# A change to a kernel

A Trainium2 kernel in raw Bass. Each change is traced through the code before it is run; then its result is given, and at the end why.

## The kernel

This version passes the check below. Parts that the changes do not touch are left out, as marked.

~~~python
from contextlib import ExitStack
import numpy as np
import concourse.bass as bass
from concourse import mybir
dt = mybir.dt
F32, F16, BF16, F8 = dt.float32, dt.float16, dt.bfloat16, dt.float8e4
I32, U16, U8 = dt.int32, dt.uint16, dt.uint8
ALU = mybir.AluOpType
ACT = mybir.ActivationFunctionType
# ... lines 10 to 20 stand in the diff
class Tally:
    def __init__(self, handle):
        self.handle, self.n = handle, 0
    def up(self):
        self.n += 1
        return 1
def build_program(nc, x, src, dst, et, g_w, g_ih, g_hh, g_bih, g_bhh, c_w0, c_b0, c_w1, c_b1,
                  r_w, r_self, m_win, m_bin, m_rw, m_rb, m_ww, m_wb, m_w1, m_b1, m_w2, m_b2,
                  m_cw, m_cb, m_wout, m_bout, out):
    N, D = x.shape
    E = src.shape[0]
    NT = -(-N // P)
# ... lines 33 to 61 stand in the diff
    NE = NWK + NSG
    FB = m_w1.shape[3] // P
    GROUPS = [slice(i, min(i + LT, NT)) for i in range(0, NT, LT)]
    NGR = len(GROUPS)
    vec, act, pool, pe, sp = nc.vector, nc.scalar, nc.gpsimd, nc.tensor, nc.sync
    top = ExitStack()
    made = []
    def sem(name, ctx=top):
        return ctx.enter_context(nc.semaphore(name))
    def sbuf(ctx, name, shape, dtype):
        made.append(name)
        return ctx.enter_context(nc.sbuf_tensor(f"{name}_{len(made)}", shape, dtype))
    def barrier():
        nc.all_engine_barrier()
# ... lines 76 to 80 left out
        ts = tiles_of(ch)
        return P if len(ts) > 1 else rows_of(ts[0][0]), ts[0][0], len(ts)
    def chunk_of(i):
        return max(k for k in range(NCH) if CUT[k] <= i * P)
    def node_rows(ap):
        return ap[0:FULL, :].rearrange("(i p) f -> p i f", p=P), ap[FULL:N, :]
    steps = Tally(sem("dve_steps"))
# ... lines 88 to 96 stand in the diff
    sdv = sd.rearrange("(i p) n -> p i n", p=P)
    deg_row = nc.dram_tensor("deg_row", (N,), F32).ap()
# ... lines 99 to 105 stand in the diff
    ones_f = sbuf(top, "ones_f", [P, P], F32)
    flag = sbuf(top, "flag", [1, 1], I32)
    xn = sbuf(top, "x_nodes", [P, NT, D], F32)
    x_in, windows_in = sem("x_in"), sem("windows_in")
# ... lines 110 to 411 stand in the diff
        sp_counts()
        barrier()
        pool.sem_clear(range(dst_in.num, strip_out[1].num + 1))
        barrier()
    ln_centered, ln_squared, ln_varied, ln_rooted = sem("ln_centered"), sem("ln_squared"), sem("ln_varied"), sem("ln_rooted")
    ln_scaled, ln_high, ln_low, rows_turned, rows_kept = sem("ln_scaled"), sem("ln_high"), sem("ln_low"), sem("rows_turned"), sem("rows_kept")
    ln_stages = {"n": 0, "split": 0, "rows": 0}
    class Norm:
        def __init__(self, ctx, hn, h16=None, residual=False):
# ... lines 421 to 423 left out
            self.base, self.split = ln_stages["n"], ln_stages["split"]
            ln_stages["n"] += NGR
            ln_stages["split"] += NGR if h16 is not None else 0
        def at(self, g):
            return self.base + g + 1
# ... lines 429 to 432 left out
        def wide(self, g, k):
            s = GROUPS[g]
            return self.st[:, k, s, None].to_broadcast([P, s.stop - s.start, D])
        def dve(self, among=()):
            hn, st, h16 = self.hn, self.st, self.h16
            for x_ in range(NGR + 3):
                if x_ in among:
                    among[x_]()
                if x_ < NGR:
                    s = GROUPS[x_]
                    vec.tensor_reduce(st[:, 0, s], xn[:, s, :], axis=AX.X, op=ALU.add).then_inc(steps.handle, steps.up())
# ... lines 444 to 446 left out
                    vec.tensor_tensor(hn[:, s, :], xn[:, s, :], self.wide(x_, 0), ALU.subtract).then_inc(ln_centered, 1)
                if 0 <= x_ - 1 < NGR:
                    s = GROUPS[x_ - 1]
                    vec.wait_ge(ln_squared, self.at(x_ - 1))
                    vec.tensor_reduce(st[:, 1, s], self.square(x_ - 1), axis=AX.X, op=ALU.add).then_inc(steps.handle, steps.up())
# ... lines 452 to 459 left out
                if 0 <= x_ - 3 < NGR:
                    g = x_ - 3
                    s = GROUPS[g]
                    if h16 is not None:
                        vec.wait_ge(ln_high, self.split_at(g))
                        vec.scalar_tensor_tensor(h16[:, 1, s, :], hn[:, s, :], FIXED, h16[:, 0, s, :], ALU.mult, ALU.subtract).then_inc(ln_low, 1)
                    if self.residual:
                        vec.wait_ge(ln_scaled, self.at(g))
                        vec.tensor_tensor(xn[:, s, :], xn[:, s, :], hn[:, s, :], ALU.add).then_inc(steps.handle, steps.up())
        def act(self):
            for x_ in range(NGR + 2):
# ... lines 471 to 477 left out
                if 0 <= x_ - 2 < NGR and self.h16 is not None:
                    s = GROUPS[x_ - 2]
                    act.wait_ge(ln_scaled, self.at(x_ - 2))
                    act.activation(self.h16[:, 0, s, :], self.hn[:, s, :], ACT.Copy, scale=FIXED).then_inc(ln_high, 1)
# ... lines 482 to 484 left out
    class Rows:
        def __init__(self, norm, ht):
            self.norm, self.ht, self.base = norm, ht, ln_stages["rows"]
            ln_stages["rows"] += NGR
        def last(self):
            return self.base + NGR
        def pe(self):
            for g, s in enumerate(GROUPS):
                pe.wait_ge(ln_scaled, self.norm.at(g))
                if g >= 2:
                    pe.wait_ge(rows_kept, self.base + g - 1)
                at = 0
                for i in range(s.start, s.stop):
                    r_ = rows_of(i)
                    m = pe.transpose(bank[6 + g % 2][:, at:at + r_], self.norm.hn[0:r_, i, :], ident[0:r_, 0:r_])
                    at += r_
                m.then_inc(rows_turned, 1)
        def act(self):
            for g, s in enumerate(GROUPS):
                n_ = min(s.stop * P, N) - s.start * P
                act.wait_ge(rows_turned, self.base + g + 1)
                act.activation(self.ht[:, s.start * P:s.start * P + n_], bank[6 + g % 2][:, 0:n_], ACT.Copy).then_inc(rows_kept, 1)
    def power_scale(m, sc_, inv_, work):
        vec.tensor_scalar(work, m, 1e-15, None, ALU.max).then_inc(steps.handle, steps.up())
        settle()
        vec.tensor_scalar(work.bitcast(I32), work.bitcast(I32), 0x7F800000, None, ALU.bitwise_and).then_inc(steps.handle, steps.up())
        settle()
        vec.tensor_scalar(sc_.bitcast(I32), work.bitcast(I32), -1.0, float((127 + 14 + 127) << 23), ALU.mult, ALU.add).then_inc(steps.handle, steps.up())
        vec.tensor_scalar(inv_.bitcast(I32), work.bitcast(I32), float(14 << 23), None, ALU.subtract).then_inc(steps.handle, steps.up())
        settle()
    def pe_turn_to_nodes(bk, of, ch):
        for i, k in tiles_of(ch):
            m = pe.transpose(bank[bk][:, k * P:k * P + P], of[:, k * P:k * P + P], ident[:])
        return m
    deg_in, inv_out = sem("deg_in"), sem("inv_out")
    deg_rooted = sem("deg_rooted")
    def degrees():
        with ExitStack() as c:
            nd = sbuf(c, "nd", [EP, 3, N // EP], F32)
            def sp_degrees():
                sp.dma_start(nd[:, 0, :], deg_row.rearrange("(p c) -> p c", p=EP)).then_inc(deg_in, 16)
# ... lines 526 to 551 left out
    class Symmetric:
# ... lines 553 to 572 left out
        def pe_step(self, also=None):
            if self.pe_at == 2 * NPIECE:
                return
            n, half = self.pe_at // 2, self.pe_at % 2
# ... lines 577 to 588 left out
        def pe_bank_free(self, bk):
            last = self.pe_at - 1 if (self.pe_at - 1) % 2 == bk - 6 else self.pe_at - 2
            if last >= 0:
                pe.wait_ge(sym_added, last + 1)
        def dve_step(self):
            if self.dve_at == 2 * NPIECE:
                return
            n, half = self.dve_at // 2, self.dve_at % 2
# ... lines 597 to 609 left out
    def block_gru(sym):
# ... lines 611 to 614 left out
        with ExitStack() as c:
# ... lines 616 to 627 left out
            def pe_gru():
# ... lines 629 to 636 left out
                def other(bk):
# ... lines 638 to 768 left out
            def dve_gru():
# ... lines 770 to 793 left out
                def finish(l, ci):
# ... lines 795 to 801 left out
                    else:
                        hi, lo = (h16[(l + 1) % 2][0:r_, part, i0:i0 + n_, :] for part in range(2))
# ... lines 804 to 834 left out
    c_in, c_summed, c_summed_kept, c_mixed, c_mixed_kept = (sem("c_" + n) for n in ("in", "summed", "summed_kept", "mixed", "mixed_kept"))
    c_scaled, c_again, c_turned, c_high, c_low = (sem("c_" + n) for n in ("scaled", "again", "turned", "high", "low"))
    c_summed2, c_summed2_kept, c_looped, c_mixed2, c_biased, c_turned2, c_added = (
        sem("c_" + n) for n in ("summed2", "summed2_kept", "looped", "mixed2", "biased", "turned2", "added"))
    def block_gcn():
        AHEAD = 2
        with ExitStack() as c:
# ... lines 842 to 848 left out
            sc = sbuf(c, "c_sc", [P, 4], F32)
# ... lines 850 to 934 left out
            def dve_gcn():
# ... lines 936 to 956 left out
                for ci in range(NCH):
                    r_, i0, n_ = chunk_rows(CH[ci])
                    hi, lo = (h16[0:r_, part, i0:i0 + n_, :] for part in range(2))
# ... lines 960 to 996 left out
    def block_relations(part):
# ... lines 998 to 1000 left out
        UNITS = [(ch, h) for ch in CR for h in range(2)]
        PIECES_R = [(u, p0) for u in range(len(UNITS)) for p0 in range(0, NT, PT)]
# ... lines 1003 to 1005 left out
        with ExitStack() as c:
# ... lines 1007 to 1031 left out
            def sp_relations():
# ... lines 1033 to 1036 left out
                def fetch(n):
                    if n >= len(PIECES_R):
                        return
                    u, p0 = PIECES_R[n]
# ... lines 1041 to 1058 left out
            def pe_relations():
# ... lines 1060 to 1104 left out
                for n, (u, p0) in enumerate(PIECES_R):
                    (c_, cw), h = UNITS[u]
                    pair = bank_pair(u)
# ... lines 1108 to 1126 left out
            def act_relations():
                def unit_kept(u):
                    cw, pair = UNITS[u][0][1], bank_pair(u)
# ... lines 1130 to 1142 left out
            def dve_relations():
                def spread(n):
                    if n >= len(PIECES_R):
                        return
                    u, p0 = PIECES_R[n]
# ... lines 1148 to 1164 left out
                def behind(u, k):
# ... lines 1166 to 1188 left out
                    if 2 <= k < 2 + nt:
                        i, t = ts[k - 2]
                        done = tiles_before[u] + t
# ... lines 1192 to 1237 left out
    def block_experts(part):
# ... lines 1239 to 1242 left out
        with ExitStack() as c:
# ... lines 1244 to 1250 left out
            sc = sbuf(c, "m_sc", [P, 4], F32)
# ... lines 1252 to 1257 left out
            with ExitStack() as c0:
# ... lines 1259 to 1263 left out
                def pool_inputs():
                    pool.iota(prio[:], pattern=[[-1, NE]], base=NE, channel_multiplier=0,
                              allow_small_or_imprecise_dtypes=True).then_inc(prio_made, 1)
# ... lines 1267 to 1326 left out
            with ExitStack() as c0:
# ... lines 1328 to 1334 left out
                PNO = {p_: k for k, p_ in enumerate(ORDER)}
# ... lines 1336 to 1367 left out
                def sp_layer(l):
                    for k, (n_, e) in enumerate(ORDER):
# ... lines 1370 to 1375 left out
                        else:
                            w_, nb = (m_w1, KB) if n_ == "w1" else (m_w2, FB)
# ... lines 1378 to 1828 left out
                        vec.scalar_tensor_tensor(e_[o][:], e_["et"][:], float(NP), e_[k][:], ALU.mult, ALU.add).then_inc(steps.handle, steps.up())
# ... lines 1830 to 2370 left out
        steps.n = steps_at_branch
# ... lines 2372 to 2392 left out
~~~

## The check

Each version is built for the chip and then run in the instruction-level simulator with its race detector on. The run must end, and the outputs must be finite and agree with the reference within bounds. A version can fail by a data race, a semaphore race, a deadlock, NaN or inf, wrong values, a read of memory that it has not written, or a refusal by the build. The simulator fills memory that was never written with NaN and refuses most reads of bytes that still belong to an earlier tile.

## Change 1, to the kernel above

~~~diff
--- before.py
+++ after.py
@@ -10,11 +10,12 @@
 AX = mybir.AxisListType
 P = 128
 BANK = 512
-WN = 5
-SLOTS = 2
-ALIGN = 32
-GW = 8
-COUNT_SCALE = 0.25
+WN = 2
+ALIGN = 16
+HALO = 112
+UW = 6
+GU = 6
+COUNT_SCALE = 32.0
 EPS = 1e-5
 FIXED = 4096.0
 LT = 4
@@ -33,29 +34,31 @@
     NP = NT * P
     TAIL = N - (NT - 1) * P
     FULL = (NT - 1) * P
-    NW = -(-N // WN)
-    NG = -(-NW // GW)
-    NWP = NG * GW
-    NC = NWP * WN
-    U = SLOTS * GW
-    WB = -(-NWP // P)
+    GW = UW * GU
+    NU = -(-N // (WN * UW))
+    NG = -(-NU // GU)
+    NC = NU * UW * WN
+    WB = -(-NG * GW // P)
+    NWP = WB * P
     WCOL = WN * NT
-    SLOTN = SLOTS * P
-    STRIP = 4
+    HC = 2 * WCOL
+    STRIP = 2
     SW = STRIP * GW * WN
     NSTR = -(-NG // STRIP)
-    assert NSTR * SW == NP and 4 * WCOL <= BANK
+    assert NC <= NP and NG % STRIP == 0 and 2 * (WCOL + HC) <= BANK
     NREL = r_w.shape[0]
     NCH = -(-NP // BANK)
     CUT = [P * (NT * k // NCH + (NT * k % NCH > 0)) for k in range(NCH + 1)]
     CH = [(a, min(b, N) - a) for a, b in zip(CUT, CUT[1:])]
+    ER = P
     EP = 125
     EC = E // EP
-    LG = EC // ALIGN
-    assert EC % ALIGN == 0 and D == P and NREL == 8
     NLG = E // ALIGN
-    TROWS = -(-(NLG + 1) // 64) * 64
-    EPAD = TROWS * ALIGN + SLOTN - E
+    LG = -(-NLG // ER)
+    LGE = LG + LG % 2
+    EW = LG * ALIGN
+    EROWS, EREST = E // EW, E % EW
+    assert E % ALIGN == 0 and EROWS == ER - 1 and EREST >= HALO and ALIGN + HALO == P and D == P and NREL == 8 and N < 4096
     NLAY, H = m_rw.shape[0], m_win.shape[1]
     KB = H // P
     NWK, NSG = m_ww.shape[1], m_w1.shape[1]
@@ -88,9 +91,7 @@
     mark = {}
     def settle():
         vec.wait_ge(steps.handle, steps.n)
-    epk = nc.dram_tensor("edge_words", (E + EPAD,), I32).ap()
-    last_dram = nc.dram_tensor("last_dst", (NLG,), I32).ap()
-    tbl = nc.dram_tensor("slot_table", (TROWS, SLOTN), I32).ap()
+    tbl = nc.dram_tensor("slot_table", (ER * LG, P), I32).ap()
     pd = nc.dram_tensor("packed_counts", (NP, NP), I32).ap()
     sd = nc.dram_tensor("packed_sym", (NP, NP), I32).ap()
     pdv = pd.rearrange("(i p) n -> p i n", p=P)
@@ -99,7 +100,8 @@
     dinv_row = nc.dram_tensor("dinv_row", (N,), F32).ap()
     invd_row = nc.dram_tensor("invd_row", (N,), F32).ap()
     xpark = nc.dram_tensor("x_parked", (P, NT * D), F32).ap()
-    bank = [top.enter_context(nc.psum_tensor(f"bank{i}", [P, BANK], F32)) for i in range(8)]
+    psum = top.enter_context(nc.psum_tensor("psum", [P, 8 * BANK], F32))
+    bank = [psum[:, i * BANK:(i + 1) * BANK] for i in range(8)]
     A = sbuf(top, "counts", [P, NT, NC], F8)
     ident = sbuf(top, "ident", [P, P], F32)
     ones_bf = sbuf(top, "ones_bf", [P, 1], BF16)
@@ -110,302 +112,292 @@
     l_dve, l_pe, l_feat, l_sum, l_put = (sem("loop_" + n) for n in ("dve", "pe", "feat", "sum", "put"))
     X_IN = 16 * (1 + (NT - 1) // 4)
     with ExitStack() as c1:
-        dst_in, edges_in, last_out, last_in, words_out, table_out, consts_made, field_turned, field_kept_v, field_kept_a = (
-            sem(n, c1) for n in ("dst_in", "edges_in", "last_out", "last_in", "words_out", "table_out", "consts_made",
-                                 "field_turned", "field_kept_v", "field_kept_a"))
-        cols_made, onehots, all_counted, typed_counted, all_kept, typed_kept, deg_summed, deg_kept, deg_out, check_made = (
-            sem(n, c1) for n in ("cols_made", "onehots", "all_counted", "typed_counted", "all_kept", "typed_kept", "deg_summed",
-                                 "deg_kept", "deg_out", "check_made"))
+        dst_in, edges_in, consts_made, groups_below, table_out, fields_made, field_turned, field_kept, weight_kept = (
+            sem(n, c1) for n in ("dst_in", "edges_in", "consts_made", "groups_below", "table_out", "fields_made", "field_turned",
+                                 "field_kept", "weight_kept"))
+        onehots, counted, typed_kept, all_kept_a, all_kept_v, deg_summed, deg_kept, deg_out, zeros_out = (
+            sem(n, c1) for n in ("onehots", "counted", "typed_kept", "all_kept_a", "all_kept_v", "deg_summed", "deg_kept", "deg_out", "zeros_out"))
         strip_out = [sem(f"strip_out{i}", c1) for i in range(2)]
-        thr = sbuf(c1, "thr", [P, WB], F32)
-        row = sbuf(c1, "row", [P, WB], I32)
+        low_cols = sbuf(c1, "low_cols", [P, P, 2], F16)
+        pair_cols = sbuf(c1, "pair_cols", [P, NT, WN, 2], F16)
+        scal = sbuf(c1, "scal", [P, 4, NWP], F16)
         with ExitStack() as c0:
-            ew = {n: sbuf(c0, f"e_{n}", [EP, EC], I32) for n in ("src", "dst", "et", "word")}
-            pad = sbuf(c0, "pad", [1, EPAD], I32)
-            last = sbuf(c0, "last", [EP, LG], I32)
-            lastb = sbuf(c0, "lastb", [P, NLG], I32)
-            lastf = sbuf(c0, "lastf", [P, NLG], F32)
-            below = sbuf(c0, "below", [P, NLG], BF16)
-            cnt = sbuf(c0, "cnt", [P, WB], F32)
-            def dve_words():
-                vec.memset(ones_f[:], 1.0).then_inc(steps.handle, steps.up())
-                vec.memset(ones_bf[:], 1.0).then_inc(steps.handle, steps.up())
-                mark["ones"] = steps.n
-                vec.memset(xn[:, NT - 1, :], 0.0).then_inc(steps.handle, steps.up())
-                mark["x_tail"] = steps.n
-                vec.memset(pad[:], 2130706432).then_inc(steps.handle, steps.up())
-                vec.wait_ge(dst_in, 16)
-                vec.tensor_copy(last[:], ew["dst"][:, ALIGN - 1::ALIGN]).then_inc(steps.handle, steps.up())
-                mark["last"] = steps.n
-                settle()
-                vec.wait_ge(edges_in, 32)
-                vec.tensor_scalar(ew["dst"][:], ew["dst"][:], 15, None, ALU.logical_shift_left).then_inc(steps.handle, steps.up())
-                vec.tensor_scalar(ew["et"][:], ew["et"][:], 12, None, ALU.logical_shift_left).then_inc(steps.handle, steps.up())
-                settle()
-                vec.tensor_tensor(ew["word"][:], ew["dst"][:], ew["et"][:], ALU.bitwise_or).then_inc(steps.handle, steps.up())
-                settle()
-                vec.tensor_tensor(ew["word"][:], ew["word"][:], ew["src"][:], ALU.bitwise_or).then_inc(steps.handle, steps.up())
-                mark["words"] = steps.n
-                vec.wait_ge(last_in, 16)
-                vec.wait_ge(consts_made, 2)
-                vec.tensor_copy(lastf[:], lastb[:]).then_inc(steps.handle, steps.up())
-                settle()
-                for b in range(WB):
-                    vec.tensor_scalar(below[:], lastf[:], thr[:, b:b + 1], None, ALU.is_lt, ALU.add,
-                                      accum_out=cnt[:, b:b + 1]).then_inc(steps.handle, steps.up())
-                    settle()
-                vec.tensor_copy(row[:], cnt[:]).then_inc(steps.handle, steps.up())
-                mark["row"] = steps.n
-            def pool_words():
-                pool.wait_ge(steps.handle, mark["ones"])
-                pool.affine_select(out=ident[:], in_=ones_f[:], compare_op=ALU.is_equal, fill=0.0, base=0,
-                                   pattern=[[-1, P]], channel_multiplier=1).then_inc(consts_made, 1)
-                pool.iota(thr[:], pattern=[[WN * P, WB]], base=0, channel_multiplier=WN,
-                          allow_small_or_imprecise_dtypes=True).then_inc(consts_made, 1)
+            ew = {n: sbuf(c0, f"e_{n}", [ER, EW + HALO], I32) for n in ("src", "dst", "et")}
+            lasti = sbuf(c0, "lasti", [ER, 2, LGE], I32)
+            last = sbuf(c0, "last", [ER, 2, LGE], F16)
+            after_low = sbuf(c0, "after_low", [ER, LGE // 2, P, 2], F16)
+            at_high = sbuf(c0, "at_high", [ER, LGE // 2, WB, 2], F16)
+            after_high = sbuf(c0, "after_high", [ER, LGE // 2, WB, 2], F16)
+            full_below = sbuf(c0, "full_below", [ER, WB], F32)
+            ones_wide = sbuf(c0, "ones_wide", [ER, P], BF16)
+            full_low = sbuf(c0, "full_low", [ER, WB], BF16)
+            window = sbuf(c0, "window", [P, WB], I32)
+            row = sbuf(c0, "row", [P, WB], I32)
+            words = sbuf(c0, "words", [P, WB, P], I32)
+            part = [sbuf(c0, f"part{i}", [P, WB, P], I32) for i in range(5)]
+            fld = [sbuf(c0, f"fld{i}", [P, WB, P], F32) for i in range(2)]
+            other = sbuf(c0, "other", [P, WB, P], F32)
+            CHUNKS = [(i, b, min(4, WB - b)) for i in range(3) for b in range(0, WB, 4)]
+            WCHUNKS = [n for n, t in enumerate(CHUNKS) if t[0] == 2]
+            FCHUNKS = [n for n, t in enumerate(CHUNKS) if t[0] < 2]
+            def kept_before(n):
+                if CHUNKS[n - 8][0] == 2:
+                    return weight_kept, 2 * (WCHUNKS.index(n - 8) + 1)
+                return field_kept, FCHUNKS.index(n - 8) + 1
+            EROWS_AT = [(0, EROWS // 16 * 16), (EROWS // 16 * 16, EROWS)]
+            EDGE_DMAS = 16 * (len(EROWS_AT) + 1)
+            def load_edges(eng, n, edge, landed):
+                for p0, p1 in EROWS_AT:
+                    eng.dma_start(ew[n][p0:p1, :], bass.AP(edge.tensor, p0 * EW, [[EW, p1 - p0], [1, EW + HALO]])).then_inc(landed, 16)
+                eng.dma_start(ew[n][EROWS:ER, 0:EREST], edge[E - EREST:E].rearrange("(a n) -> a n", a=1)).then_inc(landed, 16)
             def sp_words():
+                sp.wait_ge(steps.handle, mark["halo"])
+                load_edges(sp, "dst", dst, dst_in)
+                load_edges(sp, "et", et, edges_in)
+                sp.wait_ge(steps.handle, mark["words"])
+                sp.dma_start(tbl[0:64 * LG, :].rearrange("(p r) c -> p r c", p=64), word_rows(0, 64)).then_inc(table_out, 16)
                 sp.wait_ge(steps.handle, mark["x_tail"])
                 sp.dma_start(xn[0:TAIL, NT - 1, :], x[FULL:N, :]).then_inc(x_in, 16)
                 for i0 in range(0, NT - 1, 4):
                     sp.dma_start(xn[:, i0:i0 + 4, :],
                                  x[i0 * P:(i0 + 4) * P, :].rearrange("(i p) f -> p i f", p=P)).then_inc(x_in, 16)
-                sp.dma_start(ew["dst"][:], dst.rearrange("(p c) -> p c", p=EP)).then_inc(dst_in, 16)
-                sp.dma_start(ew["src"][:], src.rearrange("(p c) -> p c", p=EP)).then_inc(edges_in, 16)
-                sp.dma_start(ew["et"][:], et.rearrange("(p c) -> p c", p=EP)).then_inc(edges_in, 16)
-                sp.wait_ge(steps.handle, mark["last"])
-                sp.dma_start(last_dram.rearrange("(p c) -> p c", p=EP), last[:]).then_inc(last_out, 16)
-                sp.wait_ge(last_out, 16)
-                sp.dma_start(lastb[:], bass.AP(last_dram.tensor, 0, [[0, P], [1, NLG]])).then_inc(last_in, 16)
+            def word_rows(p0, p1):
+                w = ew["src"][p0:p1, :]
+                return bass.AP(w.tensor, w.offset, [list(w.ap[0]), [ALIGN, LG], [1, P]])
             def act_words():
+                act.wait_ge(steps.handle, mark["halo"])
+                load_edges(act, "src", src, edges_in)
                 act.wait_ge(steps.handle, mark["words"])
-                act.dma_start(epk[0:E].rearrange("(p c) -> p c", p=EP), ew["word"][:]).then_inc(words_out, 16)
-                act.dma_start(epk[E:E + EPAD].rearrange("(a n) -> a n", a=1), pad[:]).then_inc(words_out, 16)
-                act.wait_ge(words_out, 32)
-                act.dma_start(tbl, bass.AP(epk.tensor, 0, [[ALIGN, TROWS], [1, SLOTN]])).then_inc(table_out, 16)
-            dve_words()
-            pool_words()
-            sp_words()
-            act_words()
-            barrier()
-        words = sbuf(c1, "words", [P, WB, SLOTN], I32)
-        scal = sbuf(c1, "scal", [P, 3, NG + P // GW, SLOTS, GW], BF16)
-        hits = sbuf(c1, "hits", [P, 1], F32)
-        TURNS = [(i, b, j) for i in range(3) for b in range(WB) for j in range(SLOTS)]
-        with ExitStack() as c0:
-            fld = [sbuf(c0, f"fld{i}", [P, WB, SLOTN], F32) for i in range(3)]
-            ti = [sbuf(c0, f"ti{i}", [P, WB, SLOTN], I32) for i in range(2)]
-            tf = [sbuf(c0, f"tf{i}", [P, WB, SLOTN], F32) for i in range(3)]
-            def field_bank(n):
-                return bank[n % 8][:, 0:P].rearrange("p (g w) -> p g w", w=GW)
-            def field_home(n):
-                i, b, j = TURNS[n]
-                g0 = b * (P // GW)
-                return scal[:, i, g0:g0 + P // GW, j, :]
-            def pool_fields():
+                act.dma_start(tbl[64 * LG:ER * LG, :].rearrange("(p r) c -> p r c", p=ER - 64), word_rows(64, ER)).then_inc(table_out, 16)
+                act.wait_ge(steps.handle, mark["low_field"])
+                act.activation(fld[0][:], part[0][:], ACT.Copy).then_inc(fields_made, 1)
+                for k, n in enumerate(WCHUNKS):
+                    b0, nb = CHUNKS[n][1:]
+                    act.wait_ge(field_turned, n + 1)
+                    for h in range(2):
+                        act.activation(scal[:, 2 + h, b0 * P:(b0 + nb) * P], bank[n % 8][:, 0:nb * P], ACT.Relu,
+                                       scale=(1.0, -1.0)[h]).then_inc(weight_kept, 1)
+            def pool_words():
+                pool.iota(low_cols[:], pattern=[[1, P], [0, 2]], base=0, channel_multiplier=0,
+                          allow_small_or_imprecise_dtypes=True).then_inc(consts_made, 1)
+                pool.iota(window[:], pattern=[[P, WB]], base=0, channel_multiplier=1).then_inc(consts_made, 1)
+                pool.iota(pair_cols[:], pattern=[[1, NT], [256, WN], [0, 2]], base=0, channel_multiplier=0,
+                          allow_small_or_imprecise_dtypes=True).then_inc(consts_made, 1)
+                pool.wait_ge(steps.handle, mark["ones"])
+                pool.affine_select(out=ident[:], in_=ones_f[:], compare_op=ALU.is_equal, fill=0.0, base=0,
+                                   pattern=[[-1, P]], channel_multiplier=1).then_inc(consts_made, 1)
                 pool.wait_ge(steps.handle, mark["row"])
-                pool.wait_ge(table_out, 16)
+                pool.wait_ge(table_out, 32)
                 for b in range(WB):
                     pool.indirect_dma_start(out=words[:, b, :], out_offset=None, in_=tbl,
                                             in_offset=bass.IndirectOffsetOnAxis(ap=row[:, b:b + 1], axis=0)
                                             ).then_inc(windows_in, 16)
-            def dve_fields():
+            def dve_words():
+                vec.memset(ew["dst"][96:ER, EREST:], 65535).then_inc(steps.handle, steps.up())
+                vec.memset(ew["src"][96:ER, EREST:], 0).then_inc(steps.handle, steps.up())
+                vec.memset(ew["et"][96:ER, EREST:], 0).then_inc(steps.handle, steps.up())
+                mark["halo"] = steps.n
+                if LGE > LG:
+                    vec.memset(lasti[:, :, LG:], 255).then_inc(steps.handle, steps.up())
+                vec.memset(ones_f[:], 1.0).then_inc(steps.handle, steps.up())
+                mark["ones"] = steps.n
+                vec.memset(ones_bf[:], 1.0).then_inc(steps.handle, steps.up())
+                vec.memset(ones_wide[:], 1.0).then_inc(steps.handle, steps.up())
+                vec.memset(xn[:, NT - 1, :], 0.0).then_inc(steps.handle, steps.up())
+                mark["x_tail"] = steps.n
+                vec.wait_ge(dst_in, EDGE_DMAS)
+                tails = ew["dst"][:, ALIGN - 1:EW:ALIGN]
+                vec.tensor_scalar(lasti[:, 0, 0:LG], tails, 1, P - 1, ALU.logical_shift_right, ALU.bitwise_and).then_inc(steps.handle, steps.up())
+                vec.tensor_scalar(lasti[:, 1, 0:LG], tails, 8, None, ALU.logical_shift_right).then_inc(steps.handle, steps.up())
+                settle()
+                vec.tensor_copy(last[:], lasti[:]).then_inc(steps.handle, steps.up())
+                vec.wait_ge(edges_in, 2 * EDGE_DMAS)
+                vec.tensor_scalar(ew["dst"][:], ew["dst"][:], 15, None, ALU.logical_shift_left).then_inc(steps.handle, steps.up())
+                vec.tensor_scalar(ew["et"][:], ew["et"][:], 12, None, ALU.logical_shift_left).then_inc(steps.handle, steps.up())
+                settle()
+                vec.tensor_tensor(ew["src"][:], ew["src"][:], ew["et"][:], ALU.bitwise_or).then_inc(steps.handle, steps.up())
+                settle()
+                vec.tensor_tensor(ew["src"][:], ew["src"][:], ew["dst"][:], ALU.bitwise_or).then_inc(steps.handle, steps.up())
+                mark["words"] = steps.n
+                vec.wait_ge(consts_made, 2)
+                lo, hi = (last[:, i].rearrange("p (k v) -> p k v", v=2)[:, :, None, :] for i in range(2))
+                vec.tensor_tensor(after_high[:], low_cols[0:ER, None, 0:WB, :].to_broadcast([ER, LGE // 2, WB, 2]),
+                                  hi.to_broadcast([ER, LGE // 2, WB, 2]), ALU.is_gt).then_inc(steps.handle, steps.up())
+                vec.tensor_tensor(at_high[:], low_cols[0:ER, None, 0:WB, :].to_broadcast([ER, LGE // 2, WB, 2]),
+                                  hi.to_broadcast([ER, LGE // 2, WB, 2]), ALU.is_equal).then_inc(steps.handle, steps.up())
+                settle()
+                vec.tensor_reduce(full_below[:], after_high[:].rearrange("p k c v -> p c k v"), axis=AX.XY, op=ALU.add).then_inc(steps.handle, steps.up())
+                vec.tensor_tensor(after_low[:], low_cols[0:ER, None, :, :].to_broadcast([ER, LGE // 2, P, 2]),
+                                  lo.to_broadcast([ER, LGE // 2, P, 2]), ALU.is_gt).then_inc(steps.handle, steps.up())
+                settle()
+                vec.tensor_copy(full_low[:], full_below[:]).then_inc(steps.handle, steps.up())
+                mark["after"] = steps.n
+                vec.wait_ge(groups_below, 1)
+                vec.tensor_copy(row[:], bank[0][:, 0:WB]).then_inc(steps.handle, steps.up())
+                mark["row"] = steps.n
                 w_ = words[:]
                 vec.wait_ge(windows_in, 16 * WB)
-                vec.tensor_scalar(ti[0][:], w_, 0, P - 1, ALU.logical_shift_right, ALU.bitwise_and).then_inc(steps.handle, steps.up())
+                vec.tensor_scalar(part[0][:], w_, 0, P - 1, ALU.logical_shift_right, ALU.bitwise_and).then_inc(steps.handle, steps.up())
+                mark["low_field"] = steps.n
+                vec.tensor_scalar(part[2][:], w_, 16, None, ALU.logical_shift_right).then_inc(steps.handle, steps.up())
                 settle()
-                vec.tensor_copy(fld[0][:], ti[0][:]).then_inc(steps.handle, steps.up())
+                vec.tensor_tensor(other[:], part[2][:], window[:, :, None].to_broadcast([P, WB, P]), ALU.not_equal).then_inc(steps.handle, steps.up())
+                vec.tensor_scalar(part[1][:], w_, 7, 256 + 31, ALU.logical_shift_right, ALU.bitwise_and).then_inc(steps.handle, steps.up())
                 settle()
-                vec.tensor_scalar(ti[0][:], w_, 15, None, ALU.logical_shift_right).then_inc(steps.handle, steps.up())
+                vec.scalar_tensor_tensor(fld[1][:], other[:], 2047.0, part[1][:], ALU.mult, ALU.max).then_inc(steps.handle, steps.up())
+                mark["pair_field"] = steps.n
+                vec.tensor_scalar(part[3][:], w_, 13, 3 << 25, ALU.logical_shift_left, ALU.bitwise_and).then_inc(steps.handle, steps.up())
+                vec.tensor_scalar(part[4][:], w_, 14, 1, ALU.logical_shift_right, ALU.bitwise_and).then_inc(steps.handle, steps.up())
                 settle()
-                vec.tensor_copy(tf[0][:], ti[0][:]).then_inc(steps.handle, steps.up())
+                vec.tensor_scalar(part[4][:], part[4][:], 31, 1 << 30, ALU.logical_shift_left, ALU.bitwise_or).then_inc(steps.handle, steps.up())
                 settle()
-                vec.tensor_tensor(tf[0][:], tf[0][:], thr[:, :, None].to_broadcast([P, WB, SLOTN]), ALU.subtract).then_inc(steps.handle, steps.up())
-                settle()
-                vec.tensor_scalar(tf[1][:], tf[0][:], 0.0, float(WN - 1), ALU.max, ALU.min).then_inc(steps.handle, steps.up())
-                settle()
-                vec.tensor_tensor(tf[2][:], tf[0][:], tf[1][:], ALU.is_equal).then_inc(steps.handle, steps.up())
-                settle()
-                vec.tensor_reduce(hits[:], tf[2][:], axis=AX.XY, op=ALU.add).then_inc(steps.handle, steps.up())
-                settle()
-                vec.tensor_scalar(tf[2][:], tf[2][:], -1000.0, 1000.0, ALU.mult, ALU.add).then_inc(steps.handle, steps.up())
-                vec.tensor_scalar(ti[0][:], w_, 7, 31, ALU.logical_shift_right, ALU.bitwise_and).then_inc(steps.handle, steps.up())
-                settle()
-                vec.tensor_copy(fld[1][:], ti[0][:]).then_inc(steps.handle, steps.up())
-                settle()
-                vec.scalar_tensor_tensor(fld[1][:], tf[1][:], float(2 * NT), fld[1][:], ALU.mult, ALU.add).then_inc(steps.handle, steps.up())
-                vec.tensor_scalar(ti[0][:], w_, 14, 1, ALU.logical_shift_right, ALU.bitwise_and).then_inc(steps.handle, steps.up())
-                settle()
-                vec.tensor_copy(tf[1][:], ti[0][:]).then_inc(steps.handle, steps.up())
-                settle()
-                vec.scalar_tensor_tensor(fld[1][:], tf[1][:], float(NT), fld[1][:], ALU.mult, ALU.add).then_inc(steps.handle, steps.up())
-                settle()
-                vec.tensor_tensor(fld[1][:], fld[1][:], tf[2][:], ALU.add).then_inc(steps.handle, steps.up())
-                settle()
-                vec.tensor_scalar(fld[1][:], fld[1][:], 255.0, None, ALU.min).then_inc(steps.handle, steps.up())
-                vec.tensor_scalar(ti[0][:], w_, 12, 3, ALU.logical_shift_right, ALU.bitwise_and).then_inc(steps.handle, steps.up())
-                settle()
-                vec.tensor_scalar(ti[1][:], ti[0][:], float(1 << 25), float(127 << 23), ALU.mult, ALU.add).then_inc(steps.handle, steps.up())
-                settle()
-                vec.tensor_copy(fld[2][:], ti[1][:].bitcast(F32)).then_inc(steps.handle, steps.up())
-                mark["fields"] = steps.n
-                for n in range(0, len(TURNS), 2):
+                vec.tensor_tensor(part[3][:], part[3][:], part[4][:], ALU.bitwise_or).then_inc(steps.handle, steps.up())
+                mark["weight_field"] = steps.n
+                for n in FCHUNKS:
+                    i, b0, nb = CHUNKS[n]
                     vec.wait_ge(field_turned, n + 1)
-                    vec.tensor_copy(field_home(n), field_bank(n)).then_inc(field_kept_v, 1)
-            def act_fields():
-                for n in range(1, len(TURNS), 2):
-                    act.wait_ge(field_turned, n + 1)
-                    act.activation(field_home(n), field_bank(n), ACT.Copy).then_inc(field_kept_a, 1)
-            def pe_fields():
-                pe.wait_ge(steps.handle, mark["fields"])
-                pe.wait_ge(consts_made, 1)
-                for n, (i, b, j) in enumerate(TURNS):
+                    vec.tensor_copy(scal[:, i, b0 * P:(b0 + nb) * P], bank[n % 8][:, 0:nb * P]).then_inc(field_kept, 1)
+            def pe_words():
+                pe.wait_ge(steps.handle, mark["after"])
+                pe.matmul(bank[0][:, 0:WB], ones_wide[:], full_low[:], start=True, stop=False)
+                for g in range(LG):
+                    m = pe.matmul(bank[0][:, 0:WB], after_low[:, g // 2, :, g % 2], at_high[:, g // 2, :, g % 2],
+                                  start=False, stop=(g == LG - 1))
+                m.then_inc(groups_below, 1)
+                pe.wait_ge(consts_made, 4)
+                for n, (i, b0, nb) in enumerate(CHUNKS):
+                    if b0 == 0:
+                        pe.wait_ge(fields_made, 1) if i == 0 else pe.wait_ge(steps.handle, mark[("", "pair_field", "weight_field")[i]])
+                    if n == 0:
+                        pe.wait_ge(steps.handle, mark["row"])
                     if n >= 8:
-                        kept = field_kept_a if n % 2 else field_kept_v
-                        pe.wait_ge(kept, (n - 8) // 2 + 1)
-                    pe.transpose(bank[n % 8][:, 0:P], fld[i][:, b, j * P:(j + 1) * P], ident[:]).then_inc(field_turned, 1)
-            pool_fields()
-            dve_fields()
-            act_fields()
-            pe_fields()
+                        done, value = kept_before(n)
+                        pe.wait_ge(done, value)
+                    f = part[3][:].bitcast(F32) if i == 2 else fld[i][:]
+                    for k in range(nb):
+                        m = pe.transpose(bank[n % 8][:, k * P:(k + 1) * P], f[:, b0 + k, :], ident[:])
+                    m.then_inc(field_turned, 1)
+            dve_words()
+            sp_words()
+            act_words()
+            pool_words()
+            pe_words()
             barrier()
-        HC = 2 * WCOL
-        cols = sbuf(c1, "cols", [P, HC, U], BF16)
-        oh_s = [sbuf(c1, f"oh_s{i}", [P, P, U], BF16) for i in range(2)]
-        oh_w = [sbuf(c1, f"oh_w{i}", [P, P, U], BF16) for i in range(2)]
-        oh_c = [sbuf(c1, f"oh_c{i}", [P, HC, U], BF16) for i in range(2)]
+        PAIRS = GW // 2
+        UC = WCOL + HC
+        HB = BANK // 2
+        oh_s = [sbuf(c1, f"oh_s{i}", [P, PAIRS, P, 2], F16) for i in range(2)]
+        oh_c = [sbuf(c1, f"oh_c{i}", [P, PAIRS, UC, 2], F16) for i in range(2)]
         strip = [sbuf(c1, f"strip{i}", [P, NT, SW], I32) for i in range(2)]
-        codes, found = (sbuf(c1, n_, [P, NT, SW // 4], I32) for n_ in ("codes", "found"))
-        degs = sbuf(c1, "degs", [1, NP], F32)
-        chk = sbuf(c1, "chk", [P, 2], F32)
-        chr_ = sbuf(c1, "chr", [1, 4], F32)
-        AB, HB, DB = (0, 1), (2, 3, 4, 5, 6), 7
+        zeros = sbuf(c1, "zeros", [P, NT, NP - NC], I32)
+        degs = sbuf(c1, "degs", [1, NC], F32)
+        edges = sbuf(c1, "edges", [1, 1], F32)
+        def strip_after(g):
+            return g // STRIP - 1 if g % STRIP == 1 and g > STRIP else None
+        def strip_units(j):
+            return min((j + 1) * STRIP * GU, NU)
         def strip_span(j):
             return j * SW, min(SW, NC - j * SW)
-        def strip_after(g):
-            return g // STRIP - 1 if g % STRIP == 1 and g > STRIP else None
-        def strip_groups(j):
-            return min((j + 1) * STRIP, NG)
-        def pool_counts():
-            pool.iota(cols[:], pattern=[[1, HC], [0, U]], base=0, channel_multiplier=0,
-                      allow_small_or_imprecise_dtypes=True).then_inc(cols_made, 1)
+        def units_of(g):
+            return range(g * GU, min((g + 1) * GU, NU))
+        def unit_columns(u):
+            cols = psum[:, unit_at(u, 0):unit_at(u, UW)].rearrange("p (w c) -> p w c", w=UW)
+            return (cols[:, :, 0:WCOL].rearrange("p w (s x) -> p s w x", s=NT),
+                    cols[:, :, WCOL:UC].rearrange("p w (s y) -> p s w y", s=NT))
+        def unit_counts(u):
+            return A[:, :, u * UW * WN:(u + 1) * UW * WN].rearrange("p s (w x) -> p s w x", w=UW)
+        def by_dve(n):
+            return -(-n // GU)
+        def await_units(eng, n):
+            eng.wait_ge(typed_kept, n)
+            eng.wait_ge(all_kept_v, by_dve(n))
+            if n > 1:
+                eng.wait_ge(all_kept_a, n - by_dve(n))
         def dve_counts():
-            vec.memset(codes[:], 0).then_inc(steps.handle, steps.up())
-            settle()
-            vec.wait_ge(cols_made, 1)
-            def codes_of(j):
-                c_, w_ = strip_span(j)
-                vec.wait_ge(all_kept, 2 * strip_groups(j))
-                o = codes[:, :, 0:w_ // 4]
-                vec.tensor_tensor(o, o, A[:, :, c_:c_ + w_].bitcast(I32), ALU.bitwise_or).then_inc(steps.handle, steps.up())
-                settle()
+            def keep_first(g):
+                vec.wait_ge(counted, g * GU + 1)
+                vec.tensor_scalar(unit_counts(g * GU), unit_columns(g * GU)[0], COUNT_SCALE, None, ALU.mult, saturate=False).then_inc(all_kept_v, 1)
+            vec.memset(zeros[:], 0).then_inc(steps.handle, steps.up())
+            mark["zeros"] = steps.n
             for g in range(NG):
                 q = g % 2
-                sc = [scal[:, i, g].rearrange("p j w -> p (j w)")[:, None, :] for i in range(3)]
+                sc = [scal[:, i, g * GW:(g + 1) * GW].rearrange("p (k v) -> p k v", v=2)[:, :, None, :] for i in range(4)]
                 if g >= 2:
-                    vec.wait_ge(typed_counted, 4 * (g - 1))
-                vec.tensor_tensor(oh_c[q][:], cols[:], sc[1].to_broadcast([P, HC, U]), ALU.is_equal).then_inc(onehots, 1)
-                vec.tensor_tensor(oh_s[q][:], cols[:, 0:P, :], sc[0].to_broadcast([P, P, U]), ALU.is_equal).then_inc(onehots, 1)
-                vec.wait_ge(onehots, 3 * g + 2)
-                vec.tensor_tensor(oh_w[q][:], oh_s[q][:], sc[2].to_broadcast([P, P, U]), ALU.mult).then_inc(onehots, 1)
-                if g == (NSTR - 1) * STRIP:
-                    vec.wait_ge(strip_out[(NSTR - 1) % 2], 16 * ((NSTR - 1) // 2))
-                    vec.memset(strip[(NSTR - 1) % 2][:], 0).then_inc(steps.handle, steps.up())
-                    mark["strip_cleared"] = steps.n
-                if strip_after(g) is not None:
-                    codes_of(strip_after(g))
-            codes_of(NSTR - 1)
-            vec.tensor_scalar(codes[:], codes[:], 6, 0x01010101, ALU.logical_shift_right, ALU.bitwise_and).then_inc(steps.handle, steps.up())
+                    vec.wait_ge(counted, GU * (g - 1))
+                vec.tensor_tensor(oh_c[q][:, :, 0:WCOL, :], pair_cols[:].rearrange("p s x v -> p (s x) v")[:, None].to_broadcast([P, PAIRS, WCOL, 2]),
+                                  sc[1].to_broadcast([P, PAIRS, WCOL, 2]), ALU.is_equal).then_inc(onehots, 1)
+                if g > 0:
+                    keep_first(g - 1)
+                vec.tensor_tensor(oh_s[q][:], low_cols[:, None].to_broadcast([P, PAIRS, P, 2]),
+                                  sc[0].to_broadcast([P, PAIRS, P, 2]), ALU.is_equal).then_inc(onehots, 1)
+                vec.wait_ge(onehots, 4 * g + 1)
+                for h in range(2):
+                    vec.tensor_tensor(oh_c[q][:, :, WCOL + h::2, :], oh_c[q][:, :, 0:WCOL, :],
+                                      sc[2 + h].to_broadcast([P, PAIRS, WCOL, 2]), ALU.mult).then_inc(onehots, 1)
+            keep_first(NG - 1)
+            vec.wait_ge(deg_kept, NSTR)
+            vec.tensor_reduce(edges[:], degs[:], axis=AX.X, op=ALU.add).then_inc(steps.handle, steps.up())
             settle()
-            vec.tensor_copy(found[:].bitcast(F32), codes[:]).then_inc(steps.handle, steps.up())
-            settle()
-            vec.tensor_reduce(chk[:, 0:1], found[:].bitcast(F32), axis=AX.XY, op=ALU.max).then_inc(steps.handle, steps.up())
-            mark["check"] = steps.n
-            vec.wait_ge(check_made, 1)
-            vec.tensor_reduce(chr_[:, 0:1], bank[6][0:1, 0:P], axis=AX.X, op=ALU.max).then_inc(steps.handle, steps.up())
-            settle()
-            vec.tensor_scalar(chr_[:, 1:2], chr_[:, 0:1], 0.0, None, ALU.is_equal).then_inc(steps.handle, steps.up())
-            vec.tensor_scalar(chr_[:, 2:3], bank[7][0:1, 0:1], float(E), None, ALU.is_equal).then_inc(steps.handle, steps.up())
-            settle()
-            vec.tensor_tensor(flag[:], chr_[:, 1:2], chr_[:, 2:3], ALU.mult).then_inc(steps.handle, steps.up())
+            vec.tensor_scalar(flag[:], edges[:], float(E), None, ALU.is_equal).then_inc(steps.handle, steps.up())
             settle()
             vec.wait_ge(x_in, X_IN)
+        def unit_at(u, w):
+            return (u % 2 * UW + w) * HB
         def pe_counts():
             def degrees_of(j):
+                await_units(pe, strip_units(j))
+                if j >= 2:
+                    pe.wait_ge(deg_kept, j - 1)
                 c_, w_ = strip_span(j)
-                pe.wait_ge(all_kept, 2 * strip_groups(j))
-                if j > 0:
-                    pe.wait_ge(deg_kept, j)
                 for i in range(NT):
-                    m = pe.matmul(bank[DB][0:1, 0:w_], ones_bf[:], A[:, i, c_:c_ + w_], start=(i == 0), stop=(i == NT - 1))
+                    m = pe.matmul(bank[6 + j % 2][0:1, 0:w_], ones_bf[:], A[:, i, c_:c_ + w_], start=(i == 0), stop=(i == NT - 1))
                 m.then_inc(deg_summed, 1)
             for g in range(NG):
                 q = g % 2
-                pe.wait_ge(onehots, 3 * (g + 1))
-                for w in range(GW):
-                    ab, pair = AB[w // 4], 4 * g + w // 2
-                    hk = HB[pair % 5]
-                    if w % 4 == 0 and g > 0:
-                        pe.wait_ge(all_kept, 2 * (g - 1) + w // 4 + 1)
-                    if w % 2 == 0 and pair >= 5:
-                        pe.wait_ge(typed_kept, pair - 4)
-                    ao = bank[ab][:, (w % 4) * WCOL:(w % 4 + 1) * WCOL]
-                    ho = bank[hk][:, (w % 2) * HC:(w % 2 + 1) * HC]
-                    for j in range(SLOTS):
-                        u = j * GW + w
-                        for half in range(2):
-                            rhs = oh_c[q][:, :, u].rearrange("p (d h s) -> p d h s", h=2, s=NT)[:, :, half, :]
-                            t_a = pe.matmul(ao, oh_s[q][:, :, u], rhs, start=(j == 0 and half == 0),
-                                            stop=(j == SLOTS - 1 and half == 1))
-                        if w % 4 == 3 and j == SLOTS - 1:
-                            t_a.then_inc(all_counted, 1)
-                        t_h = pe.matmul(ho, oh_w[q][:, :, u], oh_c[q][:, :, u], start=(j == 0), stop=(j == SLOTS - 1))
-                    if w % 2 == 1:
-                        t_h.then_inc(typed_counted, 1)
+                pe.wait_ge(onehots, 4 * (g + 1))
+                for u in units_of(g):
+                    if u >= 2:
+                        await_units(pe, u - 1)
+                    for w in range(UW):
+                        k, v = ((u % GU) * UW + w) // 2, w % 2
+                        m = pe.matmul(psum[:, unit_at(u, w):unit_at(u, w) + UC], oh_s[q][:, k, :, v], oh_c[q][:, k, :, v],
+                                      start=True, stop=True)
+                    m.then_inc(counted, 1)
                 if strip_after(g) is not None:
                     degrees_of(strip_after(g))
             degrees_of(NSTR - 1)
-            pe.wait_ge(steps.handle, mark["check"])
-            pe.wait_ge(deg_kept, NSTR)
-            pe.wait_ge(typed_kept, 4 * NG)
-            pe.matmul(bank[7][0:1, 0:1], hits[:], ones_f[:, 0:1], start=True, stop=True)
-            pe.transpose(bank[6][0:1, 0:P], chk[:, 0:1], ident[:]).then_inc(check_made, 1)
         def act_counts():
             def degrees_of(j):
+                act.wait_ge(deg_summed, j + 1)
                 c_, w_ = strip_span(j)
-                act.wait_ge(deg_summed, j + 1)
-                act.activation(degs[:, c_:c_ + w_], bank[DB][0:1, 0:w_], ACT.Copy, scale=1.0 / COUNT_SCALE).then_inc(deg_kept, 1)
+                act.activation(degs[:, c_:c_ + w_], bank[6 + j % 2][0:1, 0:w_], ACT.Copy, scale=1.0 / COUNT_SCALE).then_inc(deg_kept, 1)
             for g in range(NG):
                 j = g // STRIP
                 if g % STRIP == 0 and j >= 2:
                     act.wait_ge(strip_out[j % 2], 16 * (j // 2))
-                if g == (NSTR - 1) * STRIP:
-                    act.wait_ge(steps.handle, mark["strip_cleared"])
-                for w in range(1, GW, 2):
-                    pair = 4 * g + w // 2
-                    act.wait_ge(typed_counted, pair + 1)
-                    d0 = (g % STRIP) * GW * WN + (w - 1) * WN
-                    o = strip[j % 2][:, :, d0:d0 + 2 * WN].bitcast(U16).rearrange("p s (x h) -> p x h s", h=2)
-                    act.activation(o, bank[HB[pair % 5]][:, 0:2 * HC].rearrange("p (x h s) -> p x h s", h=2, s=NT),
-                                   ACT.Copy).then_inc(typed_kept, 1)
-                    if w % 4 == 3:
-                        act.wait_ge(all_counted, 2 * g + w // 4 + 1)
-                        d0 = g * GW * WN + (w - 3) * WN
-                        act.activation(A[:, :, d0:d0 + 4 * WN].rearrange("p s x -> p x s"),
-                                       bank[AB[w // 4]][:, 0:4 * WCOL].rearrange("p (x s) -> p x s", s=NT), ACT.Copy,
-                                       scale=COUNT_SCALE, saturate=False).then_inc(all_kept, 1)
+                for u in units_of(g):
+                    act.wait_ge(counted, u + 1)
+                    d0 = (u % (STRIP * GU)) * UW * WN
+                    act.activation(strip[j % 2][:, :, d0:d0 + UW * WN].bitcast(U16).rearrange("p s (w y) -> p s w y", w=UW),
+                                   unit_columns(u)[1], ACT.Copy, scale=0.5).then_inc(typed_kept, 1)
+                    if u % GU:
+                        act.activation(unit_counts(u), unit_columns(u)[0], ACT.Copy, scale=COUNT_SCALE, saturate=False).then_inc(all_kept_a, 1)
                 if strip_after(g) is not None:
                     degrees_of(strip_after(g))
             degrees_of(NSTR - 1)
         def sp_counts():
+            sp.wait_ge(steps.handle, mark["zeros"])
+            sp.dma_start(pdv[:, :, NC:NP], zeros[:]).then_inc(zeros_out, 16)
             for j in range(NSTR):
-                sp.wait_ge(all_kept, 2 * strip_groups(j))
-                sp.wait_ge(typed_kept, 4 * strip_groups(j))
-                sp.dma_start(pdv[:, :, j * SW:(j + 1) * SW], strip[j % 2][:]).then_inc(strip_out[j % 2], 16)
+                sp.wait_ge(typed_kept, strip_units(j))
+                c_, w_ = strip_span(j)
+                sp.dma_start(pdv[:, :, c_:c_ + w_], strip[j % 2][:, :, 0:w_]).then_inc(strip_out[j % 2], 16)
             sp.wait_ge(deg_kept, NSTR)
             sp.dma_start(deg_row.rearrange("(a n) -> a n", a=1), degs[:, 0:N]).then_inc(deg_out, 16)
             sp.wait_ge(deg_out, 16)
+            sp.wait_ge(zeros_out, 16)
             for j in (NSTR - 2, NSTR - 1):
                 sp.wait_ge(strip_out[j % 2], 16 * (j // 2 + 1))
-        pool_counts()
         dve_counts()
         pe_counts()
         act_counts()
~~~

### Trace

1. The hunks, in order.
   - Constants: WN=2, ALIGN=16, HALO=112, UW=GU=6, COUNT_SCALE=32.
   - Geometry: GW, NU, NG, NC, STRIP=2, edge rows ER/EW.
   - DRAM: `epk` and `last_dram` go; `tbl` becomes (ER*LG, P).
   - PSUM: one tensor `psum`, with `bank` as slices of it.
   - Table phase: overlapping edge rows in SBUF, group counts by matmul into bank 0, fields transposed in chunks, `scal` in F16.
   - Count phase: 12-column units, banks 0-2 and 3-5, degrees in 6 and 7, `zeros`, ACT and DVE both reading units, a shorter flag test.

2. Sizes. The old asserts, `x_in` grouping and division by EP fit NT=25, N=3125, NP=3200. E is not printed; E=100000 satisfies the row assertion and is used as the example.
   - GW=36, NU=261, NG=44, NC=3132, WB=13, WCOL=50, HC=100, SW=144, NSTR=22.
   - LG=49, LGE=50, EW=784, EROWS=127, EREST=432.
   - The assertions hold: 3132<=3200, 44%2=0, 300<=512, 432>=112.

3. Do the edge rows leave bytes unwritten? Row p reads 896 words from p*784; row 126 ends at 99680, inside E. Row 127 gets 432 words, and its rest comes from `vec.memset(ew["dst"][96:ER, EREST:], 65535)` and its two neighbours. Both loaders wait for `mark["halo"]`, so the memset precedes the overwrite of rows 96 to 126. Three DMAs per array give 48; `dst_in` waits for 48 and `edges_in` for 96, the full totals. `word_rows` reaches 48*16+128=896, exactly the row end, and its partition step is in dim 0. Every word is written.

4. Is the window row number right? A group's last window is dst>>1, split into low 7 bits and `dst>>8`. The ones matmul adds groups with high < b; the 49 matmuls add high == b and low < c. `lasti` column 49 is memset to 255, and only g=0..48 is multiplied, while the reduction over 50 sees 255 as not below. Padding gives high 255 too. The result is at most 6250, inside 6272 table rows. Row 6250 is row 127, column 432, all padding. Counts up to 50 are exact in BF16, and PSUM adds in fp32. One start clears bank 0 and the rest accumulate.

5. Do the fields fit F16? The pair field is src tile plus 256 times dst parity, at most 280, or 2047 for a foreign window. Padding 65535<<15 gives 32767 after the shift by 16, never a window. `part[3]` becomes ±2^(1+4k), k=0..3, at most 8192. ACT keeps Relu of both signs, and `scale=0.5` restores 16^k for the U16 codes. All are exact.

6. Chunk banks in `pe_words`: 12 chunks on 8 banks. n=0 waits for `mark["row"]`, so the DVE read of bank 0 has ended. n=8 waits `field_kept` >= 1 and n=11 waits >= 4, the readers of chunks 0 and 3. ACT writes `fld[0]` after `low_field` and PE waits `fields_made`. `window` is the second `consts_made`, and the identity the fourth. The two table DMAs give 32, which Pool awaits. This closes.

7. Space in the count phase: `scal` 13312, `oh_s` 18432, `oh_c` 21600, strips 28800, zeros 6800, `degs` 12528 bytes and columns about 700 make roughly 102 KB. The replaced set was about 107 KB on the same sizes, and `A` shrinks from 79000 to 78300. Growth is no threat.

8. Column layout. `pair_cols` runs s then x, and `WCOL + h::2` gives 50 columns ending at 149. The typed part is therefore s, then (x h), y=4. The strip target is 24 U16 values over w=6, also y=4. Window g*36+(u%6)*6+w maps to dst 12u+2w. The last unit, 260, fills columns 3120 to 3131, and the last strip is 108 wide. `zeros` fills 3132 to 3199. Nothing in `pd` remains unwritten.

9. Unit reuse. Unit 2 overwrites banks 0-2 after `await_units(pe, 1)`: typed 1, DVE 1. Unit 8 asks for 7: typed 7, DVE 2, ACT 5, which are units 0 and 6 and the five between. At the end, n=261: DVE 44, ACT 217=43*5+2. Each matmul writes 150 columns from a multiple of 256, inside one bank. Degrees j waits `deg_kept` >= j-1 before reusing bank 6+j%2.

10. Can DVE and PE block each other? At g=2 DVE waits `counted` >= 6; group 0 needs unit 0 kept, done in iteration 1. `keep_first(1)` waits `counted` >= 7, and PE has onehots 8 from iteration 1. Its later units need that copy, which follows without waiting for them. At g=43 `keep_first(42)` follows the same order, then `keep_first(43)` waits 259. Degrees run at g=3 to 43 for j=0 to 20, then 21, in both PE and ACT. Strip waits reach 176 on each semaphore. No cycle appears.

11. One-hot buffers: group g waits for `GU * (g - 1)` counted, so group g-2 has been read. The multiplication waits onehots 4g+1, its own input. PE waits 4(g+1).

12. Do ACT and DVE meet in a bank? `keep_first` reads columns 0:50 of unit 6g after `counted` >= 6g+1; ACT reads the typed columns of the same unit after the same value. Nothing orders these reads. The Trainium skill's PSUM page says that read against read from two engines in one bank and quadrant also collides on the chip. No bytes overlap and neither writes, so a byte-level detector has no conflicting pair. This remains open as a bank conflict.

13. Counts of 8 times 32 give 256, outside the finite counts intended; the old code also rejected counts from 8. The flag is meant to select the other branch then. Ordinary counts up to 7 give 224. `scale=1.0 / COUNT_SCALE` follows the change; other users are left out. The flag sum covers 3132 written entries. The clear range still starts at `dst_in` and ends at `strip_out[1]`, with `zeros_out` inside and awaited.

14. Weighing: values, waits and space close. The riskiest access is the shared-bank read of step 12, whose reads name disjoint columns, while `await_units` closes it against the next PE write. A simulator check of read-read banks would make B the failure. The forecast is a pass, with that reservation.

Verdict before the run: it passes the check (chance of passing: 73 in 100).

### Result

The version failed with a data race.

~~~text
PsumBankConflict: PSUM bank conflict (core 0): Activation READ(psum) and the earlier DVE READ(psum) both use PSUM bank 0, partitions 0-31, and nothing orders them: the earlier instruction is DVE instruction #45 and engine Activation is only synchronized with DVE instructions through #43.
Prior Instruction I-310 : DVE TensorScalarPtr wait:S[counted]>=1 out=[dt.float8e4@counts_1_set:[[78300, 128], [3132, 25], [1, 12]]] in=[dt.float32@psum_set:[[4096, 128], [2, 25], [256, 6], [1, 2]], 32] op0=AluOpType.mult reverse0=False op1=AluOpType.bypass reverse1=False apply_transpose=False is_tensor_scalar_addr=False is_scalar_tensor_tensor=False is_tensor_tensor_scan=False negate_second_output=False  update:S[all_kept_v]++1
Current Instruction I-3682 : ACT Activation wait:S[counted]>=1 out=[dt.uint16@strip0_36_set:[[7200, 128], [288, 25], [1, 24]]] in=[dt.float32@psum_set+50:[[4096, 128], [4, 25], [256, 6], [1, 4]], 0, 0.5, 0] func=ActivationFunctionType.Copy  update:S[typed_kept]++1
~~~

## Trying a fix

Step 12 found it: I-310 (DVE, `keep_first(0)`) and I-3682 (ACT, typed columns at +50) both wait only `counted` >= 1 and read PSUM bank 0. Each first unit 6g repeats it; ACT needs `all_kept_v` >= g + 1 before reading.

~~~diff
--- before.py
+++ after.py
@@ -378,4 +378,6 @@
                 for u in units_of(g):
                     act.wait_ge(counted, u + 1)
+                    if u % GU == 0:
+                        act.wait_ge(all_kept_v, g + 1)
                     d0 = (u % (STRIP * GU)) * UW * WN
                     act.activation(strip[j % 2][:, :, d0:d0 + UW * WN].bitcast(U16).rearrange("p s (w y) -> p s w y", w=UW),
~~~

The wait puts the ACT read of unit 6g behind the DVE read in all three banks; the other units are read by ACT alone. `keep_first(g)` needs earlier units kept and unit 6g counted, never the typed copy of unit 6g, so no cycle forms. The next `all_kept_v` increment follows the counted ones through PE. The remaining risk is a value fault that the early stop hid, likely in left-out users of the new scale or banks. Chance of passing: 83 in 100.

The patched version passed the check.

The pass confirms that unit 6g's two reads needed an order and that the wait adds no deadlock; it shows nothing of a chip, where the patched version was not run. The patch cures the fault; in return ACT can no longer read the typed columns of unit 6g before or beside the DVE read of that unit. Making `keep_first` wait `typed_kept` >= 6g + 1 is another place to mend it, not tried.

## Why change 1 failed

Two engines may not access one PSUM bank and 32-partition quadrant unordered, even for two reads of disjoint columns; the Trainium skill's PSUM page and the checker agree. Before the change ACT alone read PSUM during the counting loop, bank 7 with the degrees included, and DVE read banks 6 and 7 only after `check_made`. A chip would be harmed whenever the reads overlap: the skill page measured ScalarE and VectorE reads colliding, with error 1004 and wrong data.

The trace in hindsight. Step 12 reached the exact pair and the rule, then set them aside: "a byte-level detector has no conflicting pair". It assumed that the race detector compares bytes, although the skill page it cited counts a read against a read in one bank and quadrant as a collision and guards PSUM by bank. Step 14 compounded this with "`await_units` closes it against the next PE write", which orders PE after the two readers and never the readers against each other. A fault was named as the riskiest access and closed by a line about another pair. Steps 9 and 10 hold, and the patched version rests on them: PE reuses a unit's banks only after both readers, and DVE never waits for the typed copy of the unit it is about to read.

To carry over. When a change splits one engine's PSUM evacuation between ScalarE and VectorE, check every pair of reads by bank and quadrant, not by column; a shared wait on the TensorE semaphore orders neither reader against the other.
